# Re-pacing of the Vector engine's layer-norm statistics and expert-choice steps, with the matching schedule constants

A Trainium2 kernel in raw Bass, reviewed for correctness before it was run.

## The reference

~~~python
import numpy as np
import jax
import jax.numpy as jnp
def _softmax(x, axis=-1):
    return jax.nn.softmax(x, axis=axis)
def _gelu(x):
    return jax.nn.gelu(x, approximate=True)
def _silu(x):
    return jax.nn.silu(x)
def _sigmoid(x):
    return jax.nn.sigmoid(x)
def _layernorm(x, axis=-1, eps=1e-05):
    m = jnp.mean(x, axis=axis, keepdims=True)
    v = jnp.var(x, axis=axis, keepdims=True)
    return (x - m) / jnp.sqrt(v + eps)
def _scatter_add(tgt, idx, src, axis=0):
    return tgt.at[idx].add(src)
def _segment_sum(src, seg, n):
    return jax.ops.segment_sum(src, seg, n)
kernel_name = 'mk_lm_tower_d1_tok_ids1024_r4_e93758'
def setup_inputs(seed: int=0):
    np.random.seed(seed)
    _w = jnp.asarray
    def _rec_inputs():
        import jax
        import jax.numpy as jnp
        _rk = jax.random.key(seed)
        x = jax.random.randint(jax.random.fold_in(_rk, 1), (16, 1024), 0, 12564, jnp.int32)
        return x
    x = _rec_inputs()
    def _L0_tok_setup():
        import jax, jax.numpy as jnp
        import numpy as np
        VOCAB = 50257
        NUM_DIM = 256
        BATCH = 4
        SEQ = 1024
        key = jax.random.key(seed)
        k_tok, k_w, k_b = jax.random.split(key, 3)
        tokens = jax.random.randint(k_tok, (BATCH, SEQ), 0, VOCAB)
        weight = jax.random.normal(k_w, (NUM_DIM, VOCAB), dtype=jnp.float32) * 0.02
        bias = jax.random.normal(k_b, (NUM_DIM,), dtype=jnp.float32) * 0.02
        return {'tokens': tokens, 'weight': weight, 'bias': bias}
    _L0_tok_all = _L0_tok_setup()
    _L0_tok_in = {k: v for k, v in _L0_tok_all.items() if k in ('weight', 'bias')}
    del _L0_tok_all
    def _L0_attn_setup():
        import jax, jax.numpy as jnp
        import numpy as np
        EMBED_DIM = 256
        NUM_HEADS = 16
        HEAD_DIM = EMBED_DIM // NUM_HEADS
        SCALE = HEAD_DIM ** (-0.5)
        key = jax.random.key(seed)
        ks = jax.random.split(key, 5)
        B, N, C = (2, 512, EMBED_DIM)
        x = jax.random.normal(ks[0], (B, N, C), dtype=jnp.float32)
        w_qkv = jax.random.normal(ks[1], (3 * C, C), dtype=jnp.float32) * C ** (-0.5)
        b_qkv = jax.random.normal(ks[2], (3 * C,), dtype=jnp.float32) * 0.01
        w_out = jax.random.normal(ks[3], (C, C), dtype=jnp.float32) * C ** (-0.5)
        b_out = jax.random.normal(ks[4], (C,), dtype=jnp.float32) * 0.01
        return {'x': x, 'w_qkv': w_qkv, 'b_qkv': b_qkv, 'w_out': w_out, 'b_out': b_out}
    _L0_attn_all = _L0_attn_setup()
    _L0_attn_in = {k: v for k, v in _L0_attn_all.items() if k in ('w_qkv', 'b_qkv', 'w_out', 'b_out')}
    del _L0_attn_all
    def _L0_ffn_setup():
        import jax, jax.numpy as jnp
        import numpy as np
        D_MODEL = 256
        D_FF = 512
        NUM_EXPERTS = 16
        TOP_K = 2
        CAPACITY_FACTOR = 1.25
        BATCH, SEQ = (4, 512)
        key = jax.random.key(seed)
        k0, k1, k2, k3 = jax.random.split(key, 4)
        x = jax.random.normal(k0, (BATCH, SEQ, D_MODEL), jnp.float32)
        gate_w = jax.random.normal(k1, (NUM_EXPERTS, D_MODEL), jnp.float32) / np.float32(np.sqrt(D_MODEL))
        w1 = jax.random.normal(k2, (NUM_EXPERTS, D_MODEL, D_FF), jnp.float32) / np.float32(np.sqrt(D_MODEL))
        w2 = jax.random.normal(k3, (NUM_EXPERTS, D_FF, D_MODEL), jnp.float32) / np.float32(np.sqrt(D_FF))
        return {'x': x, 'gate_w': gate_w, 'w1': w1, 'w2': w2}
    _L0_ffn_all = _L0_ffn_setup()
    _L0_ffn_in = {k: v for k, v in _L0_ffn_all.items() if k in ('gate_w', 'w1', 'w2')}
    del _L0_ffn_all
    return {'x': x, 'L0_tok_weight': _L0_tok_in['weight'], 'L0_tok_bias': _L0_tok_in['bias'], 'L0_attn_w_qkv': _L0_attn_in['w_qkv'], 'L0_attn_b_qkv': _L0_attn_in['b_qkv'], 'L0_attn_w_out': _L0_attn_in['w_out'], 'L0_attn_b_out': _L0_attn_in['b_out'], 'L0_ffn_gate_w': _L0_ffn_in['gate_w'], 'L0_ffn_w1': _L0_ffn_in['w1'], 'L0_ffn_w2': _L0_ffn_in['w2']}
def reference(x, L0_tok_weight, L0_tok_bias, L0_attn_w_qkv, L0_attn_b_qkv, L0_attn_w_out, L0_attn_b_out, L0_ffn_gate_w, L0_ffn_w1, L0_ffn_w2):
    import jax
    import jax.numpy as jnp
    def _L0_tok_ref(tokens, weight, bias):
        import jax, jax.numpy as jnp
        import numpy as np
        VOCAB = 50257
        NUM_DIM = 256
        BATCH = 4
        SEQ = 1024
        table = weight.T
        return jnp.take(table, tokens, axis=0) + bias
    def _L0_attn_ref(x, w_qkv, b_qkv, w_out, b_out):
        import jax, jax.numpy as jnp
        import numpy as np
        EMBED_DIM = 256
        NUM_HEADS = 16
        HEAD_DIM = EMBED_DIM // NUM_HEADS
        SCALE = HEAD_DIM ** (-0.5)
        B, N, C = x.shape
        H, D = (NUM_HEADS, HEAD_DIM)
        qkv = x @ w_qkv.T + b_qkv
        qkv = qkv.reshape(B, N, 3, H, D)
        q = qkv[:, :, 0].transpose(0, 2, 1, 3)
        k = qkv[:, :, 1].transpose(0, 2, 1, 3)
        v = qkv[:, :, 2].transpose(0, 2, 1, 3)
        scores = jnp.einsum('bhnd,bhmd->bhnm', q, k) * SCALE
        attn = jax.nn.softmax(scores, axis=-1)
        out = jnp.einsum('bhnm,bhmd->bhnd', attn, v)
        out = out.transpose(0, 2, 1, 3).reshape(B, N, C)
        return out @ w_out.T + b_out
    def _L0_ffn_ref(x, gate_w, w1, w2):
        import jax, jax.numpy as jnp
        import numpy as np
        D_MODEL = 256
        D_FF = 512
        NUM_EXPERTS = 16
        TOP_K = 2
        CAPACITY_FACTOR = 1.25
        BATCH, SEQ = (4, 512)
        B, S, d = x.shape
        T = B * S
        E, K = (NUM_EXPERTS, TOP_K)
        capacity = int(CAPACITY_FACTOR * T * K / E)
        xf = x.reshape(T, d)
        logits = xf @ gate_w.T
        probs = jax.nn.sigmoid(logits)
        top_vals, sel = jax.lax.top_k(probs, K)
        weights = top_vals / (top_vals.sum(-1, keepdims=True) + 1e-06)
        flat_sel = sel.reshape(-1)
        onehot = jax.nn.one_hot(flat_sel, E, dtype=jnp.int32)
        ranks = jnp.take_along_axis(jnp.cumsum(onehot, axis=0), flat_sel[:, None], axis=1)[:, 0] - 1
        valid = ranks < capacity
        sentinel = E * capacity
        slot = jnp.where(valid, flat_sel * capacity + ranks, sentinel)
        x_rep = jnp.repeat(xf, K, axis=0)
        padded = jnp.zeros((sentinel + 1, d), xf.dtype).at[slot].set(x_rep)
        padded = padded[:sentinel].reshape(E, capacity, d)
        h = jax.nn.gelu(jnp.einsum('ecd,edf->ecf', padded, w1), approximate=False)
        out_padded = jnp.einsum('ecf,efd->ecd', h, w2).reshape(sentinel, d)
        gathered = out_padded[jnp.minimum(slot, sentinel - 1)]
        gathered = jnp.where(valid[:, None], gathered, jnp.zeros((), xf.dtype))
        out = (gathered * weights.reshape(-1)[:, None]).reshape(T, K, d).sum(axis=1)
        return out.reshape(B, S, d)
    h = _L0_tok_ref(x, L0_tok_weight, L0_tok_bias)
    h = h + _L0_attn_ref(_layernorm(h, axis=-1), L0_attn_w_qkv, L0_attn_b_qkv, L0_attn_w_out, L0_attn_b_out)
    h = h + _L0_ffn_ref(_layernorm(h, axis=-1), L0_ffn_gate_w, L0_ffn_w1, L0_ffn_w2)
    return h
_drawn_inputs = setup_inputs
def setup_inputs(seed=0):
    import zlib
    import numpy as np
    out = dict(_drawn_inputs(seed))
    spreads = {}
    factors = {'L0_attn_b_qkv': 3.524, 'L0_attn_b_out': 4.326}
    for name, (base, spread) in spreads.items():
        noise = np.random.default_rng([zlib.crc32(name.encode()), seed]).standard_normal(out[name].shape)
        drawn = base * np.exp(spread * noise) if base else spread * noise
        out[name] = jnp.asarray(drawn.astype(out[name].dtype))
    for name, factor in factors.items():
        out[name] = (out[name] * factor).astype(out[name].dtype)
    return out
~~~

## The kernel before

This version passed the check below.

Parts that the change does not touch are left out, as marked.

~~~python
from contextlib import ExitStack
import concourse.bass as bass
from concourse import mybir
P = 128
F32 = mybir.dt.float32
F32R = mybir.dt.float32r
BF16 = mybir.dt.bfloat16
I32 = mybir.dt.int32
U32 = mybir.dt.uint32
ALU = mybir.AluOpType
ACT = mybir.ActivationFunctionType
AX = mybir.AxisListType
EPS = 1e-5
HEADS = 16
HD = 16
G = 4
HG = HEADS // G
C = 256
CC = C // P
N = 1024
NT = N // P
E_ = 16
F = 512
FC = F // P
STEPS = 2 * NT * 2
WIN = G * STEPS
LEAD = 42
KQ = 6 * HD
KS = KQ + 3
Q_TERMS = (0, 0, 0, 1, 1, 2)
K_TERMS = (0, 1, 2, 0, 1, 0)
ROW = C + 2
TE = 5
SC = 2 * STEPS
RING = tuple(i % 3 for i in range(SC - 1)) + (1,)
BT_AT = (14, 16, 18, 20)
OP_AT = (25, 29, 32, 35)
XT_AT = (62, 64, 66, 68)
X2T_AT = (78, 80, 82, 84)
GATE_AT, RANK_AT = 89, 100
SEND_AT = (108, 121)
def small_work(t):
    if t < 0:
        return None
    g, o = t // STEPS, t % STEPS
    if o == 6:
        return "o_turn", g - 1, 1
    if o in (8, 10):
        return "qk", g + 2, (o - 8) // 2
    if o == 12:
        return "v", g // 2 * 2 + 2, g % 2
    if o == 22:
        return "o_turn", g, 0
    if o == 27:
        return "max_turn", g + 1, 0
    for name, at, rel in (("on_turn", BT_AT, -1), ("out", OP_AT, -1), ("x_turn", XT_AT, 1), ("x2_turn", X2T_AT, -1)):
        if t in at:
            return name, 4 * rel, at.index(t)
    if t == GATE_AT:
        return "gate", -4, 0
    if t == RANK_AT:
        return "rank", -4, 0
    return None
def bank_user_before(i):
    return max(k for k in range(i - SC, i) if RING[k % SC] == RING[i])
def is_int(x):
    return isinstance(x, int)
def wait(eng, sem, value, begun=None):
    if not is_int(value) or value > 0:
        if begun is not None and not is_int(value):
            value = eng.to_reg(value)
            eng.wait_ge(begun, 1)
        eng.wait_ge(sem, value)
def attention_and_routing(nc, begun, dram, NB, CAP):
    SLOTS = E_ * CAP
    SB = CAP // TE // P
    ctx = ExitStack()
    with ctx:
        def sb(name, shape, dt=F32):
            return ctx.enter_context(nc.sbuf_tensor(name, shape, dt))
        def sem(name):
            return ctx.enter_context(nc.semaphore(name))
        ident = sb("ident", [P, P])
        ident_bf = sb("ident_bf", [P, P], BF16)
        before_bf = sb("before_bf", [P, P], BF16)
        ones_bf = sb("ones_bf", [P, P], BF16)
        expert_iota = sb("expert_iota", [P, E_])
        minus_half = sb("minus_half", [P, NT])
# ... lines 89 to 98 left out
        tok = sb("tok", [P, NT], I32)
        emb = sb("emb", [P, NT, C])
        stat1 = sb("stat1", [P, NT, 6])
        mv1 = sb("mv1", [P, NT, 2])
        rstd1 = sb("rstd1", [P, NT])
        xn = sb("xn", [P, NT, C])
# ... lines 105 to 121 left out
        resid = sb("resid", [P, NT, C])
        h2 = sb("h2", [P, NT, C])
        stat2 = sb("stat2", [P, NT, 6])
        mv2 = sb("mv2", [P, NT, 2])
        rstd2 = sb("rstd2", [P, NT])
        xn2 = sb("xn2", [P, NT, ROW])
        gate_e = sb("gate_e", [P, NT, E_])
        gate_p = sb("gate_p", [P, NT, E_])
        top8 = sb("top8", [P, NT, 8])
        top8_at = sb("top8_at", [P, NT, 8], U32)
        gsum = sb("gsum", [P, NT])
        weight2 = sb("weight2", [P, NT, 2])
        sel = sb("sel", [P, NT, 2])
# ... lines 135 to 146 left out
        s2_ps = ctx.enter_context(nc.psum_tensor("s2_ps", [P, 3, 512], F32))
        s1_ps = ctx.enter_context(nc.psum_tensor("s1_ps", [P, 3, 512], F32))
        o_ps = ctx.enter_context(nc.psum_tensor("o_ps", [P, 512], F32))
        m_ps = ctx.enter_context(nc.psum_tensor("m_ps", [P, 512], F32))
# ... lines 151 to 155 left out
        emb_in = sem("emb_in")
        emb_b = sem("emb_b")
        stats1 = sem("stats1")
        var1 = sem("var1")
        rstd1_s = sem("rstd1_s")
        xn_s = sem("xn_s")
        x_turn = sem("x_turn")
        xT_s = sem("xT_s")
# ... lines 164 to 188 left out
        out_mm = sem("out_mm")
        h2_s = sem("h2_s")
        h2_st = sem("h2_st")
        stats2 = sem("stats2")
        var2 = sem("var2")
        rstd2_s = sem("rstd2_s")
        xn2_s = sem("xn2_s")
        x2_turn = sem("x2_turn")
        x2T_s = sem("x2T_s")
        gate_mm = sem("gate_mm")
        gate_s = sem("gate_s")
        route = sem("route")
        rank_mm = sem("rank_mm")
        picked_s = sem("picked_s")
# ... lines 203 to 209 left out
        CONSTS = 12 + G
        def taken(work, w):
            name, lu, part = work
            u, b = w * G + lu, w + lu // G
            return {
                "o_turn": (on_s, u * 2 + part + 1), "qk": (qk_out, u * 2 + part + 1), "v": (v_s, (u + part + 1) * 2),
                "max_turn": (max_rows_s, u + 1), "on_turn": (onT_s, b * 4 + part + 1), "out": (h2_s, b * 4 + part + 1),
                "x_turn": (xT_s, b * 4 + part + 1), "x2_turn": (x2T_s, b * 4 + part + 1), "gate": (gate_s, b + 1),
                "rank": (picked_s, b * 2 + 2),
# ... lines 219 to 231 left out
        with nc.Block() as block:
            @block.sync
            def _(sp):
                for dst, src in ((wqk, dram["wqk"]), (wv, dram["wv"]), (wo, dram["wo"]), (gw, dram["gw"]), (b_qk, dram["b_qk"])):
                    sp.dma_start(dst.ap(), src).then_inc(loads, 16)
                for dst, src in ((b_tok, dram["b_tok"]), (b_v, dram["b_v"]), (b_o, dram["b_o"])):
                    sp.dma_start(dst[:, :], src.rearrange("(a n) -> a n", a=1).broadcast_to((P, C))).then_inc(loads, 16)
                def window(w, flags):
                    prv, cur, nxt = flags
                    for t in range(WIN):
                        g, o = t // STEPS, t % STEPS
                        if t == 0 and nxt:
                            wait(sp, emb_in, (w + 1) * 16 * NT, begun)
                            sp.dma_start(tok[:, :], dram["tok"][w + 1]).then_inc(tok_in, 16)
# ... lines 246 to 262 left out
                        if o == 28 and here(flags, g + 1):
                            wait(sp, max_rows_s, w * G + g + 2, begun)
                            sp.dma_start(q_stack[(g + 1) % G][KQ:KS, :], max_rows[:, :]).then_inc(max_in[(g + 1) % G], 16)
                        if t == OP_AT[-1] + 2 and prv:
                            wait(sp, h2_s, w * 4, begun)
                            sp.dma_start(dram["out"][w - 1], h2[:, :, :]).then_inc(h2_st, 16)
                windows(sp, window)
                wait(sp, h2_st, 16 * NB, begun)
            @block.gpsimd
            def _(pool):
# ... lines 273 to 297 left out
                pool.wait_ge(loads, 16 * 8)
                def layer_norm(src, mv, var, rstd, dst, stat_done, var_done, rstd_done, out_done, b, apply):
                    wait(pool, stat_done, b * (2 * NT) + 2 * NT, begun)
                    pool.tensor_scalar(var, mv[:, :, 1], EPS, None, ALU.add).then_inc(var_done, 1)
                    wait(pool, var_done, b + 1, begun)
                    pool.tensor_tensor(rstd[:, :], var, minus_half[:, :], ALU.pow).then_inc(rstd_done, 1)
# ... lines 304 to 306 left out
                    for n in range(NT):
                        pool.tensor_scalar(dst[:, n, 0:C], src[:, n, :], mv[:, n, 0:1], rstd[:, n:n + 1],
                                           ALU.subtract, ALU.mult).then_inc(out_done, 1)
                def window(w, flags):
                    prv, cur, nxt = flags
                    for t in range(WIN):
                        g, o = t // STEPS, t % STEPS
                        if o in (9, 11) and here(flags, g + 2):
# ... lines 315 to 322 left out
                            pool.tensor_tensor(qk_part[2][:, cols], qk_rest[:, cols], qk_part[1][:, cols], ALU.subtract).then_inc(split_s, 1)
                        if t == OP_AT[-1] + 3:
                            if cur:
                                wait(pool, h2_s, w * 4, begun)
                                pool.tensor_tensor(resid[:, :, :], emb[:, :, :], b_o[:, :].unsqueeze(1).broadcast_to((P, NT, C)),
                                                   ALU.add).then_inc(resid_s, 1)
                            if nxt:
                                wait(pool, tok_in, (w + 1) * 16 + 16, begun)
                                wait(pool, resid_s, w + 1, begun)
                                wait(pool, xn_s, (w + 1) * NT, begun)
                                for n in range(NT):
                                    pool.indirect_dma_start(emb[:, n, :], None, dram["table"],
                                                            bass.IndirectOffsetOnAxis(ap=tok[:, n:n + 1], axis=0)).then_inc(emb_in, 16)
                        if t == 43 and nxt:
                            wait(pool, emb_in, (w + 2) * 16 * NT, begun)
                            pool.tensor_tensor(emb[:, :, :], emb[:, :, :], b_tok[:, :].unsqueeze(1).broadcast_to((P, NT, C)),
                                               ALU.add).then_inc(emb_b, 1)
                        if t == 57 and nxt:
                            wait(pool, x_turn, (w + 1) * 4, begun)
                            layer_norm(emb, mv1, var1_sb[:, :], rstd1, xn, stats1, var1, rstd1_s, xn_s, w + 1, cur)
                        if t == 60 and prv:
                            wait(pool, x2_turn, (w - 1) * 4, begun)
                            wait(pool, sent, (w - 1) * 16 * 2 * NT, begun)
                            layer_norm(h2, mv2, var2_sb[:, :], rstd2, xn2, stats2, var2, rstd2_s, xn2_s, w - 1, cur)
                        if t in SEND_AT and prv:
                            k = SEND_AT.index(t)
                            if k == 0:
                                wait(pool, slots_s, w * 3, begun)
# ... lines 351 to 353 left out
                            for n in range(NT):
                                pool.indirect_dma_start(dram["slots"], bass.IndirectOffsetOnAxis(ap=slot_at[:, n, k:k + 1], axis=0),
                                                        xn2[:, n, :], None, bounds_check=SLOTS - 1, oob_is_err=False).then_inc(sent, 16)
                pool.wait_ge(consts, CONSTS)
                windows(pool, window)
# ... lines 359 to 361 left out
            def _(act):
                def window(w, flags):
                    prv, cur, nxt = flags
                    for t in range(WIN):
                        g, o = t // STEPS, t % STEPS
                        for at, lu, nh in ((18, g, 0), (2, g - 1, 1)):
                            if o == at and here(flags, lu):
                                u = w * G + lu
                                act.wait_ge(av_s, u * NT * 2 + nh * NT + NT)
                                wait(act, o_turn, (u - 1) * 2 + nh + 1)
                                act.activation(oT[:, nh, :], o_ps[:, :], ACT.Copy).then_inc(oT_s, 1)
                        if cur:
                            hp = t % 2
                            if hp == 0:
                                wait(act, av_s, w * (WIN // 2) + t // 2 - 1)
                            for i in range(2):
                                act.wait_ge(s2_s, (w * WIN + t) * 2 + i + 1)
                                act.activation(probs[(t // 2) % 2][:, 2 * hp + i, :], s2_ps[:, RING[2 * o + i], :], ACT.Exp,
                                               scale=HD ** -0.5).then_inc(exp_s, 1)
                        work = small_work(t - 1)
                        if work is None or not here(flags, work[1]):
                            continue
                        name, lu, part = work
                        u, b, gb = w * G + lu, w + lu // G, lu % G
                        b_before, g_before = w + (lu - 1) // G, (lu - 1) % G
                        if name == "qk":
                            cols = slice(512 * part, 512 * part + 512)
                            act.wait_ge(qk_s, u * 2 + part + 1)
                            wait(act, split_s, (u - 1) * 2 + part + 1)
                            act.activation(qk_full[:, cols], m_ps[:, :], ACT.Identity, bias=b_qk[:, gb:gb + 1]).then_inc(qk_fulls, 1)
                            wait(act, stack_in[g_before], (b_before + 1) * 192)
                            act.activation(qk_part[0][:, cols], m_ps[:, :], ACT.Identity, bias=b_qk[:, gb:gb + 1]).then_inc(qk_out, 1)
                        elif name == "max_turn":
                            act.wait_ge(max_turn, u + 1)
                            wait(act, max_in[g_before], (b_before + 1) * 16)
                            act.activation(max_rows[:, :], m_bf[0:3 * HG * NT, 0:P], ACT.Copy).then_inc(max_rows_s, 1)
                        elif name in ("x_turn", "on_turn", "x2_turn"):
                            came, went, dst, free, n = {
                                "x_turn": (x_turn, xT_s, xnT, v_turn, b * G),
                                "on_turn": (on_turn, onT_s, turned, gate_mm, b),
                                "x2_turn": (x2_turn, x2T_s, turned, out_mm, b * 4 + 4),
                            }[name]
                            act.wait_ge(came, b * 4 + part + 1)
                            wait(act, free, n)
                            act.activation(dst[:, :, 2 * P * part:2 * P * part + 2 * P],
                                           m_ps[:, :].rearrange("p (c n) -> p c n", c=CC), ACT.Copy).then_inc(went, 1)
                        elif name == "gate":
                            act.wait_ge(gate_mm, b + 1)
                            wait(act, route, b * ROUTE1)
                            act.activation(gate_e[:, :, :].rearrange("p n e -> p (n e)"), m_ps[:, 0:NT * E_], ACT.Exp,
                                           scale=-1.0).then_inc(gate_s, 1)
                act.wait_ge(loads, 16 * 8)
                windows(act, window)
            @block.vector
            def _(dve):
                def then(ins, s, value):
                    ins.then_inc(s, 1)
                    dve.wait_ge(s, value)
                def statistics(src, stat, mv, stat_done, b, part):
                    for n in (2 * part, 2 * part + 1):
                        dve.bn_stats(stat[:, n, :], src[:, n, :]).then_inc(stat_done, 1)
                    wait(dve, stat_done, b * (2 * NT) + 4 * part + 2, begun)
                    for n in (2 * part, 2 * part + 1):
                        dve.bn_aggr(mv[:, n, :], stat[:, n, :]).then_inc(stat_done, 1)
                def normalise(src, mv, rstd, dst, rstd_done, out_done, b):
                    dve.wait_ge(rstd_done, b + 1)
                    for n in range(NT):
                        dve.tensor_scalar(dst[:, n, 0:C], src[:, n, :], mv[:, n, 0:1], rstd[:, n:n + 1],
                                          ALU.subtract, ALU.mult).then_inc(out_done, 1)
                def choose_experts(b, at):
                    k = b * ROUTE1
                    k2 = k + 2 + 2 * NT
                    if at == 0:
                        dve.wait_ge(gate_s, b + 1)
                        then(dve.tensor_scalar(gate_p[:, :, :], gate_e[:, :, :], 1.0, None, ALU.add), route, k + 1)
                        dve.reciprocal(gate_p[:, :, :], gate_p[:, :, :]).then_inc(route, 1)
                    elif at in (1, 2):
                        wait(dve, route, k + 2, begun)
                        for n in range(4 * at - 4, 4 * at):
                            dve.max(top8[:, n, :], gate_p[:, n, :]).then_inc(route, 1)
                    elif at in (3, 4):
                        wait(dve, route, k + 2 + NT, begun)
                        for n in range(4 * at - 12, 4 * at - 8):
                            dve.max_index(top8_at[:, n, :], top8[:, n, :], gate_p[:, n, :]).then_inc(route, 1)
                    elif at == 5:
                        dve.wait_ge(route, k2)
                        then(dve.tensor_tensor(gsum[:, :], top8[:, :, 0], top8[:, :, 1], ALU.add), route, k2 + 1)
                        dve.tensor_scalar(gsum[:, :], gsum[:, :], 1e-6, None, ALU.add).then_inc(route, 1)
                    elif at == 6:
                        dve.wait_ge(route, k2 + 2)
                        then(dve.reciprocal(gsum[:, :], gsum[:, :]), route, k2 + 3)
                        dve.tensor_tensor(weight2[:, :, :], top8[:, :, 0:2], gsum[:, :].unsqueeze(2).broadcast_to((P, NT, 2)),
                                          ALU.mult).then_inc(route, 1)
                        dve.tensor_copy(sel[:, :, :], top8_at[:, :, 0:2]).then_inc(route, 1)
                    elif at == 7:
                        dve.wait_ge(route, k2 + 5)
                        for i in range(2):
                            dve.tensor_tensor(hot[i][:, :, :], expert_iota[:, :].unsqueeze(1).broadcast_to((P, NT, E_)),
                                              sel[:, :, i:i + 1].broadcast_to((P, NT, E_)), ALU.is_equal).then_inc(route, 1)
                    elif at == 8:
                        dve.wait_ge(route, k2 + 7)
                        wait(dve, rank_mm, b)
                        dve.tensor_tensor(hot_bf[:, :, :], hot[0][:, :, :], hot[1][:, :, :], ALU.add).then_inc(route, 1)
                def give_slots(b, at):
                    k = b * ROUTE2
                    if at == 0:
                        dve.wait_ge(rank_mm, b + 1)
                        ranks = m_ps[:, 0:NT * E_].rearrange("p (n e) -> p n e", n=NT)
                        for i in range(2):
                            dve.tensor_tensor(picked[i][:, :, :], ranks, hot[i][:, :, :], ALU.mult).then_inc(picked_s, 1)
                    elif at == 1:
                        dve.wait_ge(picked_s, b * 2 + 2)
                        for i in range(2):
                            dve.tensor_reduce(rank[:, :, i], picked[i][:, :, :], AX.X, ALU.add).then_inc(route2, 1)
                        dve.tensor_reduce(hot_sum[:, :], hot_bf[:, :, :].rearrange("p n e -> p e n"), AX.X, ALU.add).then_inc(route2, 1)
                    elif at == 2:
                        dve.wait_ge(route2, k + 3)
                        dve.tensor_tensor(carry_bf[:, :], carry_bf[:, :], hot_sum[:, :], ALU.add).then_inc(route2, 1)
                        dve.tensor_scalar(valid[:, :, :], rank[:, :, :], float(CAP), None, ALU.is_lt).then_inc(route2, 1)
                        dve.scalar_tensor_tensor(slot[:, :, :], sel[:, :, :], float(CAP), rank[:, :, :], ALU.mult, ALU.add).then_inc(route2, 1)
                    elif at == 3:
                        dve.wait_ge(route2, k + 6)
                        then(dve.scalar_tensor_tensor(slot[:, :, :], slot[:, :, :], float(SLOTS), valid[:, :, :], ALU.subtract, ALU.mult), route2, k + 7)
                        wait(dve, sent, b * 16 * 2 * NT)
                        dve.tensor_scalar(slot_at[:, :, :], slot[:, :, :], float(SLOTS), None, ALU.add).then_inc(slots_s, 1)
                        dve.tensor_copy(xn2[:, :, C], token[:, :]).then_inc(slots_s, 1)
                        dve.tensor_copy(xn2[:, :, C + 1], weight2[:, :, 0]).then_inc(slots_s, 1)
                    elif at == 4:
                        dve.wait_ge(slots_s, b * 3 + 3)
                        dve.tensor_scalar(token[:, :], token[:, :], float(N), None, ALU.add).then_inc(route2, 1)
                        dve.wait_ge(route2, k + 8)
                def window(w, flags):
                    prv, cur, nxt = flags
                    for t in range(WIN):
                        g, o = t // STEPS, t % STEPS
                        ahead = t + LEAD
                        lu, step = ahead // STEPS, ahead % STEPS
                        if here(flags, lu):
                            u = w * G + lu
                            if step == 0:
                                wait(dve, neg_s, (u - 1) * 5 + 1)
                            for half in range(2):
                                dve.wait_ge(s1_s, u * 64 + step * 2 + half + 1)
                                dve.tensor_reduce(half_max[:, step, half:half + 1], s1_ps[:, RING[2 * step + half], :], AX.X, ALU.max).then_inc(s1_max, 1)
                            if step == STEPS - 1:
                                k = u * 5
                                dve.wait_ge(s1_max, u * 64 + 64)
                                then(dve.tensor_reduce(neg_max[:, :], half_max[:, :, :], AX.X, ALU.max, negate=True), neg_s, k + 1)
                                wait(dve, max_turn, u)
                                then(dve.tensor_copy(neg_part[:, 0, :], neg_max[:, :]), neg_s, k + 2)
                                then(dve.tensor_tensor(neg_rest[:, :], neg_max[:, :], neg_part[:, 0, :], ALU.subtract), neg_s, k + 3)
                                then(dve.tensor_copy(neg_part[:, 1, :], neg_rest[:, :]), neg_s, k + 4)
                                dve.tensor_tensor(neg_part[:, 2, :], neg_rest[:, :], neg_part[:, 1, :], ALU.subtract).then_inc(neg_s, 1)
                        if t - 2 in OP_AT and prv:
                            part = OP_AT.index(t - 2)
                            dve.wait_ge(h2_s, (w - 1) * 4 + part + 1)
                            if part == 0:
                                wait(dve, xn2_s, (w - 1) * NT)
                            statistics(h2, stat2, mv2, stats2, w - 1, part)
                        if t in (50, 52, 54, 56) and nxt:
                            dve.wait_ge(emb_b, w + 2)
                            if t == 50:
                                wait(dve, xn_s, (w + 1) * NT)
                            statistics(emb, stat1, mv1, stats1, w + 1, (t - 50) // 2)
                        if not cur and nxt and t == 57:
                            normalise(emb, mv1, rstd1, xn, rstd1_s, xn_s, w + 1)
                        if not cur and prv and t == 61:
                            dve.wait_ge(x2_turn, (w - 1) * 4)
                            dve.wait_ge(sent, (w - 1) * (16 * 2 * NT))
                            normalise(h2, mv2, rstd2, xn2, rstd2_s, xn2_s, w - 1)
                        if GATE_AT + 1 < t <= GATE_AT + 10 and prv:
                            choose_experts(w - 1, t - GATE_AT - 2)
                        if RANK_AT + 1 < t <= RANK_AT + 5 and prv:
                            give_slots(w - 1, t - RANK_AT - 1)
                        if t == SEND_AT[1] - 2 and prv:
                            dve.wait_ge(sent, (w * 2 - 1) * (16 * NT))
                            dve.tensor_copy(xn2[:, :, C + 1], weight2[:, :, 1]).then_inc(second_s, 1)
                        work = small_work(t - 1)
                        if work is None or not here(flags, work[1]):
                            continue
                        name, lu, part = work
                        u, b, gb = w * G + lu, w + lu // G, lu % G
                        if name == "o_turn":
                            dve.wait_ge(o_turn, u * 2 + part + 1)
                            heads = m_ps[:, :].rearrange("p (n h d) -> p n h d", n=4, h=HG)
                            sums = rsum[:, part, :].rearrange("p (n h) -> p n h", n=4)
                            then(dve.reciprocal(sums, heads[:, :, :, HD]), rsum_s, u * 2 + part + 1)
                            if gb == 0:
                                wait(dve, on_turn, b * 4)
                            dst = o_n[:, 4 * part:4 * part + 4, 64 * gb:64 * gb + 64].rearrange("p n (h d) -> p n h d", h=HG)
                            dve.tensor_tensor(dst, heads[:, :, :, 0:HD], sums.unsqueeze(3).broadcast_to((P, 4, HG, HD)), ALU.mult).then_inc(on_s, 1)
                        elif name == "v":
                            dve.wait_ge(v_turn, u + part + 1)
                            wait(dve, av_s, (u + 2 - G) * 2 * NT)
                            for i in range(2):
                                src = m_ps[:, :].rearrange("p (n g h d) -> p g n h d", n=4, g=2, h=HG)[:, i]
                                bias = b_v[:, 64 * (gb + i):64 * (gb + i) + 64].rearrange("p (h d) -> p h d", h=HG)
                                dve.tensor_tensor(v_sb[gb + i][:, 4 * part:4 * part + 4, :, 0:HD], src,
                                                  bias.unsqueeze(1).broadcast_to((P, 4, HG, HD)), ALU.add).then_inc(v_s, 1)
                        elif name == "out":
                            dve.wait_ge(out_mm, b * 4 + part + 1)
                            dve.wait_ge(resid_s, b + 1)
                            if part == 0:
                                wait(dve, h2_st, b * 16)
                                wait(dve, xn2_s, b * NT)
                            dve.tensor_tensor(h2[:, 2 * part:2 * part + 2, :], m_ps[:, :].rearrange("p (n c) -> p n c", n=2),
                                              resid[:, 2 * part:2 * part + 2, :], ALU.add).then_inc(h2_s, 1)
                        elif name == "rank":
                            give_slots(b, 0)
                for g in range(G):
                    dve.memset(k_stack[g][KQ:KS, :], 1.0).then_inc(ones_s, 1)
                dve.wait_ge(consts, CONSTS)
                dve.wait_ge(loads, 16 * 8)
                windows(dve, window)
            @block.tensor
            def _(pe):
                def turn4(src, part, done):
                    for c in range(CC):
                        for n in range(2):
                            last = pe.transpose(m_ps[:, (2 * c + n) * P:(2 * c + n + 1) * P],
                                                src[:, 2 * part + n, c * P:(c + 1) * P], ident[:, :])
                    last.then_inc(done, 1)
                def do_small(work, w):
                    name, lu, part = work
                    u, b, gb = w * G + lu, w + lu // G, lu % G
                    if name == "o_turn":
# ... lines 588 to 590 left out
                        last.then_inc(o_turn, 1)
                    elif name == "qk":
                        if part == 0:
                            pe.wait_ge(xT_s, b * 4 + 4)
# ... lines 595 to 597 left out
                        last.then_inc(qk_s, 1)
                    elif name == "v":
                        for n in range(4):
                            at = P * (4 * part + n)
                            for c in range(CC):
                                last = pe.matmul(m_ps[:, P * n:P * n + P], xnT[:, c, at:at + P], wv[:, c, 64 * gb:64 * gb + P],
                                                 start=(c == 0), stop=(c == CC - 1))
                        last.then_inc(v_turn, 1)
                    elif name == "max_turn":
                        pe.wait_ge(neg_s, u * 5 + 5)
                        pe.transpose(m_bf[0:3 * HG * NT, 0:P], neg_part[:, :, :].rearrange("p a n -> p (a n)"), ident_bf[:, :]).then_inc(max_turn, 1)
                    elif name == "on_turn":
                        pe.wait_ge(on_s, b * G * 2 + G * 2)
                        turn4(o_n, part, on_turn)
                    elif name == "x_turn":
                        pe.wait_ge(xn_s, b * NT + 2 * part + 2)
                        turn4(xn, part, x_turn)
                    elif name == "x2_turn":
                        pe.wait_ge(xn2_s, b * NT + 2 * part + 2)
                        turn4(xn2, part, x2_turn)
                    elif name == "out":
                        pe.wait_ge(onT_s, b * 4 + part + 1)
                        for n in range(2):
                            at = (2 * part + n) * P
                            for c in range(CC):
                                last = pe.matmul(m_ps[:, C * n:C * n + C], turned[:, c, at:at + P], wo[:, c, :],
                                                 start=(c == 0), stop=(c == CC - 1))
                        last.then_inc(out_mm, 1)
                    elif name == "gate":
                        pe.wait_ge(x2T_s, b * 4 + 4)
                        for n in range(NT):
# ... lines 629 to 631 left out
                        last.then_inc(gate_mm, 1)
                    elif name == "rank":
                        pe.wait_ge(route, b * ROUTE1 + ROUTE1)
                        wait(pe, route2, b * ROUTE2)
                        flat = hot_bf[:, :, :].rearrange("p n e -> p (n e)")
# ... lines 637 to 641 left out
                def window(w, flags):
                    prv, cur, nxt = flags
                    before = ("max_turn", 0, 0) if cur else ("o_turn", -1, 0) if prv else None
                    for t in range(WIN):
                        ahead = t + LEAD
# ... lines 647 to 667 left out
                        lp = (t - 1) // 2 - 1
                        if t % 2 == 1 and (cur if lp >= 0 else prv):
                            q = w * (WIN // 2) + lp
                            g, mt = (lp // 16) % G, lp % NT
# ... lines 672 to 680 left out
                        work = small_work(t)
                        if work is not None and here(flags, work[1]):
                            if before is not None:
                                wait(pe, *taken(before, w))
                            do_small(work, w)
# ... lines 686 to 690 left out
def experts(nc, begun, dram, CAP):
    ST = CAP // TE
    SB = ST // P
    YB = (SB + 1) // 2
    PAIRS = E_ // 2
    NI = E_ * TE
    HI, LO = 0, 1
    PARTS = ((HI, HI), (HI, LO), (LO, HI))
    assert ST * TE == CAP and SB * P == ST and ST <= 512
    ctx = ExitStack()
    with ctx:
        def sb(name, shape, dt=F32):
            return ctx.enter_context(nc.sbuf_tensor(name, shape, dt))
        def sem(name):
            return ctx.enter_context(nc.semaphore(name))
# ... lines 706 to 717 left out
        turn_ps = ctx.enter_context(nc.psum_tensor("turn_ps", [P, CC, 512], F32))
        hid_ps = ctx.enter_context(nc.psum_tensor("hid_ps", [P, FC, 512], F32))
        y_ps = ctx.enter_context(nc.psum_tensor("y_ps", [P, 2, 512], F32))
# ... lines 721 to 735 left out
        ADDS = 16 * SB
# ... lines 737 to 741 left out
        with nc.Block() as block:
            @block.gpsimd
            def _(pool):
# ... lines 745 to 748 left out
                def body(j, first, last):
                    for k in range(2 * TE):
# ... lines 751 to 754 left out
                        for n in range(SB):
                            pool.indirect_dma_start(dram["out_rows"], bass.IndirectOffsetOnAxis(ap=token_of[:, k % TE, n:n + 1], axis=0),
                                                    y[k % 2][:, n, :], None, compute_op=ALU.add).then_inc(added, 16)
                pairs(pool, body)
                pool.wait_ge(added, NI * ADDS)
# ... lines 760 to 887 left out
def lm_tower(nc, a, NB):
    CAP = int(1.25 * NB * N * 2 / E_)
    SLOTS = E_ * CAP
    ST = CAP // TE
    out = a["out"]
    slots = nc.dram_tensor("slot_rows", (SLOTS, ROW), F32).ap()
# ... lines 894 to 902 left out
    with ExitStack() as ctx:
        begun = ctx.enter_context(nc.semaphore("begun"))
# ... lines 905 to 924 left out
def kernel(**inputs):
# ... lines 926 to 931 left out
    a = {name: nc.dram_tensor("in_" + name, v.shape, mybir.dt.from_np(v.dtype), kind="ExternalInput").ap() for name, v in arrays.items()}
    a["out"] = nc.dram_tensor("out_rows", (out_rows(nb), C), F32, kind="ExternalOutput").ap()
# ... lines 934 to 937 left out
~~~

## The change

The change spreads the Vector engine's side work more evenly over the window, so that score reductions are not held behind bursts of small instructions. Layer-norm statistics go one token tile per step instead of two. Expert choice is cut from nine steps into twelve, most of them lighter. The gate matmul moves three steps earlier, so the longer chain still ends before the rank matmul at step 100.

~~~diff
--- before.py
+++ after.py
@@ -36,9 +36,10 @@
 BT_AT = (14, 16, 18, 20)
 OP_AT = (25, 29, 32, 35)
 XT_AT = (62, 64, 66, 68)
 X2T_AT = (78, 80, 82, 84)
-GATE_AT, RANK_AT = 89, 100
+STAT_AT = 49
+GATE_AT, RANK_AT = 86, 100
 SEND_AT = (108, 121)
 def small_work(t):
     if t < 0:
         return None
@@ -416,14 +417,12 @@
             def _(dve):
                 def then(ins, s, value):
                     ins.then_inc(s, 1)
                     dve.wait_ge(s, value)
-                def statistics(src, stat, mv, stat_done, b, part):
-                    for n in (2 * part, 2 * part + 1):
-                        dve.bn_stats(stat[:, n, :], src[:, n, :]).then_inc(stat_done, 1)
-                    wait(dve, stat_done, b * (2 * NT) + 4 * part + 2, begun)
-                    for n in (2 * part, 2 * part + 1):
-                        dve.bn_aggr(mv[:, n, :], stat[:, n, :]).then_inc(stat_done, 1)
+                def statistics(src, stat, mv, stat_done, b, n):
+                    dve.bn_stats(stat[:, n, :], src[:, n, :]).then_inc(stat_done, 1)
+                    wait(dve, stat_done, b * (2 * NT) + 2 * n + 1, begun)
+                    dve.bn_aggr(mv[:, n, :], stat[:, n, :]).then_inc(stat_done, 1)
                 def normalise(src, mv, rstd, dst, rstd_done, out_done, b):
                     dve.wait_ge(rstd_done, b + 1)
                     for n in range(NT):
                         dve.tensor_scalar(dst[:, n, 0:C], src[:, n, :], mv[:, n, 0:1], rstd[:, n:n + 1],
@@ -432,34 +431,33 @@
                     k = b * ROUTE1
                     k2 = k + 2 + 2 * NT
                     if at == 0:
                         dve.wait_ge(gate_s, b + 1)
-                        then(dve.tensor_scalar(gate_p[:, :, :], gate_e[:, :, :], 1.0, None, ALU.add), route, k + 1)
+                        dve.tensor_scalar(gate_p[:, :, :], gate_e[:, :, :], 1.0, None, ALU.add).then_inc(route, 1)
+                    elif at == 1:
+                        dve.wait_ge(route, k + 1)
                         dve.reciprocal(gate_p[:, :, :], gate_p[:, :, :]).then_inc(route, 1)
-                    elif at in (1, 2):
+                    elif at in (2, 3, 4, 5):
                         wait(dve, route, k + 2, begun)
-                        for n in range(4 * at - 4, 4 * at):
+                        for n in (2 * at - 4, 2 * at - 3):
                             dve.max(top8[:, n, :], gate_p[:, n, :]).then_inc(route, 1)
-                    elif at in (3, 4):
+                    elif at in (6, 7, 8, 9):
                         wait(dve, route, k + 2 + NT, begun)
-                        for n in range(4 * at - 12, 4 * at - 8):
+                        for n in (2 * at - 12, 2 * at - 11):
                             dve.max_index(top8_at[:, n, :], top8[:, n, :], gate_p[:, n, :]).then_inc(route, 1)
-                    elif at == 5:
+                    elif at == 10:
                         dve.wait_ge(route, k2)
                         then(dve.tensor_tensor(gsum[:, :], top8[:, :, 0], top8[:, :, 1], ALU.add), route, k2 + 1)
-                        dve.tensor_scalar(gsum[:, :], gsum[:, :], 1e-6, None, ALU.add).then_inc(route, 1)
-                    elif at == 6:
-                        dve.wait_ge(route, k2 + 2)
+                        then(dve.tensor_scalar(gsum[:, :], gsum[:, :], 1e-6, None, ALU.add), route, k2 + 2)
                         then(dve.reciprocal(gsum[:, :], gsum[:, :]), route, k2 + 3)
                         dve.tensor_tensor(weight2[:, :, :], top8[:, :, 0:2], gsum[:, :].unsqueeze(2).broadcast_to((P, NT, 2)),
                                           ALU.mult).then_inc(route, 1)
                         dve.tensor_copy(sel[:, :, :], top8_at[:, :, 0:2]).then_inc(route, 1)
-                    elif at == 7:
+                    elif at == 11:
                         dve.wait_ge(route, k2 + 5)
                         for i in range(2):
                             dve.tensor_tensor(hot[i][:, :, :], expert_iota[:, :].unsqueeze(1).broadcast_to((P, NT, E_)),
                                               sel[:, :, i:i + 1].broadcast_to((P, NT, E_)), ALU.is_equal).then_inc(route, 1)
-                    elif at == 8:
                         dve.wait_ge(route, k2 + 7)
                         wait(dve, rank_mm, b)
                         dve.tensor_tensor(hot_bf[:, :, :], hot[0][:, :, :], hot[1][:, :, :], ALU.add).then_inc(route, 1)
                 def give_slots(b, at):
@@ -511,26 +509,26 @@
                                 then(dve.tensor_copy(neg_part[:, 0, :], neg_max[:, :]), neg_s, k + 2)
                                 then(dve.tensor_tensor(neg_rest[:, :], neg_max[:, :], neg_part[:, 0, :], ALU.subtract), neg_s, k + 3)
                                 then(dve.tensor_copy(neg_part[:, 1, :], neg_rest[:, :]), neg_s, k + 4)
                                 dve.tensor_tensor(neg_part[:, 2, :], neg_rest[:, :], neg_part[:, 1, :], ALU.subtract).then_inc(neg_s, 1)
-                        if t - 2 in OP_AT and prv:
-                            part = OP_AT.index(t - 2)
-                            dve.wait_ge(h2_s, (w - 1) * 4 + part + 1)
-                            if part == 0:
-                                wait(dve, xn2_s, (w - 1) * NT)
-                            statistics(h2, stat2, mv2, stats2, w - 1, part)
-                        if t in (50, 52, 54, 56) and nxt:
-                            dve.wait_ge(emb_b, w + 2)
-                            if t == 50:
-                                wait(dve, xn_s, (w + 1) * NT)
-                            statistics(emb, stat1, mv1, stats1, w + 1, (t - 50) // 2)
+                        for n in range(NT):
+                            if t == OP_AT[n // 2] + 2 + n % 2 and prv:
+                                dve.wait_ge(h2_s, (w - 1) * 4 + n // 2 + 1)
+                                if n == 0:
+                                    wait(dve, xn2_s, (w - 1) * NT)
+                                statistics(h2, stat2, mv2, stats2, w - 1, n)
+                            if t == STAT_AT + n and nxt:
+                                dve.wait_ge(emb_b, w + 2)
+                                if n == 0:
+                                    wait(dve, xn_s, (w + 1) * NT)
+                                statistics(emb, stat1, mv1, stats1, w + 1, n)
                         if not cur and nxt and t == 57:
                             normalise(emb, mv1, rstd1, xn, rstd1_s, xn_s, w + 1)
                         if not cur and prv and t == 61:
                             dve.wait_ge(x2_turn, (w - 1) * 4)
                             dve.wait_ge(sent, (w - 1) * (16 * 2 * NT))
                             normalise(h2, mv2, rstd2, xn2, rstd2_s, xn2_s, w - 1)
-                        if GATE_AT + 1 < t <= GATE_AT + 10 and prv:
+                        if GATE_AT + 1 < t <= GATE_AT + 13 and prv:
                             choose_experts(w - 1, t - GATE_AT - 2)
                         if RANK_AT + 1 < t <= RANK_AT + 5 and prv:
                             give_slots(w - 1, t - RANK_AT - 1)
                         if t == SEND_AT[1] - 2 and prv:
~~~

## The check

The check is the build for the chip, then a run in the instruction-level simulator with its race detector on. The run must end, and the outputs must be finite and agree with the reference within bounds. The ways it can end:

A. it passes
B. a data race: two accesses to the same memory (SBUF, PSUM or DRAM) that nothing orders, a PSUM bank conflict among them
C. a semaphore race: a wait that different increments can meet, or an increment or clear that is not ordered with a wait and can change what the wait sees
D. deadlock or hang: instructions wait on each other for ever, whether the build finds the cycle, the simulator stops, or the run times out
E. NaN or inf turns up in an output or on the way
F. wrong values: finite, but they differ from the reference by more than the check allows
G. a read of memory that was never written or still holds another tile's data, or an access out of bounds
H. the build refuses the kernel: no space, an operand or instruction that the hardware rules do not allow, or a check of the builder such as low-precision accumulation
I. the chip stops the program with an error

## The review, before the run

**Statistics, counts.** Each call now does `bn_stats`, one increment, a wait for `b * (2 * NT) + 2 * n + 1`, then `bn_aggr`, one increment. Before tile n, 2n increments of this window exist, so its `bn_stats` brings 2n+1 and the wait is exact. After eight tiles the total is 16 per batch, which is what Pool's `layer_norm` waits for. Safe.

**Statistics, placement.**
- For `h2` the steps are 27, 28, 31, 32, 34, 35, 37, 38. The "out" adds run on DVE at 26, 30, 33, 36, and the wait `(w - 1) * 4 + n // 2 + 1` names the right part. Pool reads `mv2` at 60. Safe.
- For `emb` the steps are 49 to 56, after Pool's bias add at 43 (`emb_b`) and before Pool's step 57. The reuse waits on `xn_s` and `xn2_s` stay at n == 0. Safe.

**Expert choice, counts.** Increments of `route` are 1 (at 0), 1 (at 1), 8 (at 2–5), 8 (at 6–9), 5 (at 10) and 3 (at 11). That is 26, as before.
- The `max` indices `2*at-4, 2*at-3` cover 0..7 for at = 2..5. The `max_index` indices `2*at-12, 2*at-11` cover 0..7 for at = 6..9.
- The waits k+1, k+2, k+2+NT, k2, k2+1 through k2+3, k2+5 and k2+7 each match the increments issued before them.
- The range `GATE_AT + 1 < t <= GATE_AT + 13` gives t = 88..99 and at = 0..11. The rank matmul at 100 follows. Safe in itself.

**Shared `m_ps` schedule.** This place deserves the least trust. PE, ACT and DVE all take their `m_ps` work from `small_work(t)`, which can return only one item per step and tests the per-group offsets first. With `STEPS = 2 * NT * 2 = 32`, the fixed offsets 6, 8, 10, 12, 22 and 27 occupy these steps:
- g = 0: 6, 8, 10, 12, 22, 27
- g = 1: 38, 40, 42, 44, 54, 59
- g = 2: 70, 72, 74, 76, 86, 91
- g = 3: 102, 104, 106, 108, 118, 123

The old gate step 89 has o = 25 and is free. The new one is t = 86, with g = 2 and o = 86 − 64 = 22. `if o == 22: return "o_turn", g, 0` therefore returns before `if t == GATE_AT` is reached. The item `"gate", -4, 0` is never produced in any window. This holds in the drain window too: there `here` should reject the `o_turn` item (its body is not shown), and nothing takes its place.

**Consequence.**
- PE never enters the `"gate"` branch, so `last.then_inc(gate_mm, 1)` never runs.
- ACT calls `small_work(t - 1)` and so never reaches its `"gate"` branch, the only visible place that increments `gate_s`.
- DVE does not depend on `small_work` for this step. At t = 88 in the first window with `prv` (w = 1, b = 0) it calls `choose_experts(0, 0)` and executes `dve.wait_ge(gate_s, b + 1)`, which is `gate_s >= 1` against a semaphore that stays at 0.
- DVE then stops for good. It no longer reduces score banks, so PE runs out of `s1_ps` banks, and ACT and Pool stall behind PE and DVE.
- ACT's `on_turn` in the following window also waits on `gate_mm`, so a second path is blocked as well.

**Other `m_ps` steps.** `X2T_AT` 78–84 has offsets 14–20, and `RANK_AT` 100 has offset 4. Neither collides. The `before` and `taken` handoff still names real predecessors, because the missing item simply drops out. No unordered PSUM access arises before the stall.

**Races and memory before the stall.** Window 0 and the first 88 steps of window 1 differ from the passing version only in the statistics order, which keeps its waits. No new buffers, shapes or dtypes appear. The extra register-valued waits follow an existing pattern. The remaining doubt is an assertion on schedule collisions in the hidden lines, which would refuse the build instead.

A 2%, B 1%, C 1%, D 92%, E 0.5%, F 1%, G 0.5%, H 2%, I 0%.

Forecast: D

## The result

The version deadlocked.

~~~text
DeadlockException: Deadlock detected!
simulate(): machine quiescent with 9 timeline(s) still parked — deadlock:
  core 0 I-11365: parked on DeviceAcquire { device: Engine { engine: PE, component: WAIT_STAGE }, role: OTHER, parts: DeviceParts { mask: 65535, mode: 0 } }
  core 0 I-11365: parked on SemWait { wait: SyncWait { sync_type: semaphore, id: 126, ant_name: Some("s1_max"), wait_mode: sem_ge_reg, wait_value: None, wait_reg: Some("PE_tmp_11362") }, receive_overhead_ns: 29 }
  core 0 I-11367: parked on DeviceAcquire { device: Engine { engine: PE, component: WAIT_STAGE }, role: OTHER, parts: DeviceParts { mask: 65535, mode: 0 } }
  core 0 I-19307: parked on DeviceAcquire { device: Engine { engine: Activation, component: WAIT_STAGE }, role: OTHER, parts: DeviceParts { mask: 65535, mode: 0 } }
  core 0 I-284: parked on SemWait { wait: SyncWait { sync_type: semaphore, id: 129, ant_name: Some("max_rows_s"), wait_mode: sem_ge_reg, wait_value: None, wait_reg: Some("SP_tmp_256") }, receive_overhead_ns: 0 }
  core 0 I-3105: parked on SemWait { wait: SyncWait { sync_type: semaphore, id: 134, ant_name: Some("s2_s"), wait_mode: sem_ge_reg, wait_value: None, wait_reg: Some("Activation_tmp_3102") }, receive_overhead_ns: 8 }
  core 0 I-6217: parked on SemWait { wait: SyncWait { sync_type: semaphore, id: 154, ant_name: Some("gate_s"), wait_mode: sem_ge_reg, wait_value: None, wait_reg: Some("DVE_DVE_windows_fori_5197_i_snap_5200") }, receive_overhead_ns: 7 }
  core 0 I-6219: parked on DeviceAcquire { device: Engine { engine: DVE, component: WAIT_STAGE }, role: OTHER, parts: DeviceParts { mask: 65535, mode: 0 } }
  core 0 I-752: parked on SemWait { wait: SyncWait { sync_type: semaphore, id: 114, ant_name: Some("qk_fulls"), wait_mode: sem_ge_reg, wait_value: None, wait_reg: Some("Pool_tmp_747") }, receive_overhead_ns: 8 }
  The program has branches, so an instruction said to be still to come may never run.
  Core 0: DVE is stuck at I-6217 (TensorScalarPtr, kernel.py:435): gate_s (Sem154) is 0 and must be >= 1. Nothing found on this core adds to it.
  Core 0: PE is stuck at I-11365 (Matmult, kernel.py:657): s1_max (Sem126) is 518 and must be >= 519. DVE I-5211 (TensorReduce, kernel.py:503) adds 1 on each pass of its loop, and DVE is stuck in that loop at I-6217; 427 more instructions would add to it.
  Core 0: PL is stuck at I-752 (EventSemaphore, just before kernel.py:320): qk_fulls (Sem114) is 18 and must be >= 19. ACT I-1844 (Activation, kernel.py:392) adds 1 on each pass of its loop, and ACT is stuck in that loop at I-3105; 11 more instructions would add to it.
[cut]
~~~

## The repair

A later version passed the same check. Against the failing version:

~~~diff
--- before.py
+++ after.py
@@ -32,20 +32,20 @@
 ROW = C + 2
 TE = 5
 SC = 2 * STEPS
 RING = tuple(i % 3 for i in range(SC - 1)) + (1,)
 BT_AT = (14, 16, 18, 20)
 OP_AT = (25, 29, 32, 35)
 XT_AT = (62, 64, 66, 68)
 X2T_AT = (78, 80, 82, 84)
 STAT_AT = 49
-GATE_AT, RANK_AT = 86, 100
-SEND_AT = (108, 121)
+GATE_AT, RANK_AT = 88, 110
+SEND_AT = (115, 125)
 def small_work(t):
     if t < 0:
         return None
     g, o = t // STEPS, t % STEPS
     if o == 6:
         return "o_turn", g - 1, 1
     if o in (8, 10):
         return "qk", g + 2, (o - 8) // 2
     if o == 12:
~~~

## Why

The fault is one constant, `GATE_AT, RANK_AT = 86, 100`, together with the order of tests in `small_work`.

`STEPS = 2 * NT * 2` is 32, so t = 86 gives g = 2 and o = 22. `if o == 22: return "o_turn", g, 0` stands above `if t == GATE_AT:` and returns first. `small_work(86)` is therefore an "o_turn", and `"gate", -4, 0` comes back for no t. The old value 89 had o = 25, which no fixed offset uses.

PE and ACT take this work from `small_work`, and t is a Python loop variable, so neither branch named "gate" is ever emitted. PE has no `last.then_inc(gate_mm, 1)`, and ACT has no activation with `.then_inc(gate_s, 1)`. The tool says the same: "Nothing found on this core adds to it."

DVE enters expert choice by t and `prv`, not by `small_work`, through `if GATE_AT + 1 < t <= GATE_AT + 13 and prv:`. At t = 88 it runs `choose_experts(w - 1, 0)`, whose `dve.wait_ge(gate_s, b + 1)` guards the `tensor_scalar` at kernel.py:435. A required value of 1 means b = 0, hence w = 1.

The count of `s1_max` agrees. The bodies of `windows` and `here` are left out. Take a first window w = -1 that does only the next window's work, and later windows that have a next one:
- w = -1 reduces at t = 86 to 127, which is 42 steps.
- w = 0 reduces in all 128 steps.
- w = 1 reduces at t = 0 to 88, which is 89 steps. In step 88 the reductions stand before `choose_experts`.

That is 259 steps of two increments, or 518, the printed value.

The root is a waiter without a producer, not a cycle. The other engines queue behind it:
- **PE** needs `s1_max` >= 519. In DVE's code the 519th reduction belongs to t = 89, after the stuck instruction.
- **ACT** waits on `s2_s` for scores that PE, now stopped, has not produced.
- **Pool** needs `qk_fulls` >= 19. ACT gives that after the instruction where it is stuck. By `qk_s` numbering, 19 is u = 9, part 0, made from the work item at t = 104.
- **SP** waits on `max_rows_s`, which ACT raises in its "max_turn" branch.

In the repair, `GATE_AT` = 88 removes the fault. It has o = 24, which matches none of 6, 8, 10, 12, 22 and 27 and lies in none of the other tuples. The item is produced again, so this is a cure and does not merely quiet the check.

`RANK_AT` = 110 follows from that move. With the gate at 88 the twelve steps run at DVE's t = 90 to 101, so `route` is complete only at 101. A rank item left at 100 would have PE wait there for increments that DVE issues in step 101, after reducing scores that PE computes in its own step 101. That would probably be a second deadlock. It is not run, and PE's lines for those scores are left out. Step 110 has o = 14 in g = 3 and is free.

`SEND_AT` = (115, 125) has nothing to do with the missing item. It moves because slots are now finished at t = 114 (`at == 3`), just before Pool's first send. Whether the old (108, 121) would only have stalled Pool or would have failed is not shown.

The statistics and expert-choice splits remain in the passing version, so they are not at fault. The repair does not touch the silent drop in `small_work`. Another constant that it tests after the fixed offsets would lose its item in the same way if it fell on one of them.

## On a chip

Yes, a chip would hang: DVE would wait on a semaphore that no instruction in the program increments, and the other engines would stop behind it. This rests on the code and on the Trainium skill's page "Debugging Trainium Hangs", which names unsatisfiable semaphore waits as a cause of kernel hangs; no chip run is shown.

## The review in hindsight

The review was right. The deciding step was to list the fixed offsets for all four groups as absolute steps and look up the new constant there: "The new one is t = 86, with g = 2 and o = 86 − 64 = 22." It then asked who emits the item and who consumes it. PE and ACT go through `small_work`, while DVE goes by t. That gave a wait with no increment instead of a gate merely skipped everywhere, and it separated a hang from wrong values.

Its prediction agrees with the tool messages and with the count under Why: `gate_s` at 0 with 1 required, DVE in window 1 at t = 88, PE short of `s1_ps` banks, and ACT and Pool behind them. Counting the `route` increments to 26 before and after helped to clear the more visible part of the change.

## What to carry to other kernels

When a schedule is one lookup from step number to work, and several rules can match the same step, recompute every rule's steps after moving a constant and check that no two coincide. An item shadowed by an earlier `return` can disappear without an error at build, as here. Then check that each consumer keyed on the same constant by another test still has a producer: a wait whose increment is never emitted stops its engine, and whatever depends on that engine stops behind it. When a chain of steps is lengthened, also compare its last step with the first step that consumes its result.
